# A change to a kernel

A Trainium2 kernel in Tile for eight cores. Each change is traced through the code before it is run; then its result is given, and at the end why.

## The inputs

From the reference program:

~~~python
kernel_name = 'mk_sandwich_d2_jaxref_r4_b7c72c'
~~~

The reference program's inputs, by name, type and shape, before any split over the cores:

~~~text
L0_attn_x: bfloat16 [8, 512, 512]
L0_ffn_factors: bfloat16 [8, 512, 512]
L0_ffn_bias: bfloat16 [512]
L1_attn_norm_scale: bfloat16 [512]
L1_attn_split_scale: bfloat16 [512]
L1_attn_Wq: bfloat16 [512, 512]
L1_attn_Wk: bfloat16 [128, 512]
L1_attn_Wv: bfloat16 [128, 512]
L1_attn_Wo: bfloat16 [512, 512]
L1_ffn_gate_w: bfloat16 [1408, 512]
L1_ffn_up_w: bfloat16 [1408, 512]
L1_ffn_down_w: bfloat16 [512, 1408]
L1_ffn_gate_s: bfloat16 [1408]
L1_ffn_up_s: bfloat16 [1408]
L1_ffn_down_s: bfloat16 [512]
~~~

## The kernel

This version passes the check below.

~~~python
from concourse import bass, mybir
from concourse.masks import make_identity
F32 = mybir.dt.float32
BF = mybir.dt.bfloat16
ACTF = mybir.ActivationFunctionType
OP = mybir.AluOpType
AX = mybir.AxisListType
ALL = ("core_a", "core_b", "hbm")
EPS = 1e-5
NT = 4
D = 512
def input_shard_spec():
    return {
        "L0_attn_x": (ALL, None, None),
        "L0_ffn_factors": (None, ALL, None),
        "L1_attn_Wq": (ALL, None),
        "L1_attn_Wk": (ALL, None),
        "L1_attn_Wv": (ALL, None),
        "L1_attn_Wo": (None, ALL),
        "L1_ffn_gate_w": (ALL, None),
        "L1_ffn_up_w": (ALL, None),
        "L1_ffn_down_w": (None, ALL),
        "L1_ffn_gate_s": (ALL,),
        "L1_ffn_up_s": (ALL,),
    }
def kernel(tc, ins, outs):
    nc = tc.nc
    V, S, G, T = nc.vector, nc.scalar, nc.gpsimd, nc.tensor
    RG = [list(range(8))]
    out = outs[0]
    ins = {k: v[tuple(slice(None) for _ in v.shape)] for k, v in ins.items()}
    sb_cm = tc.tile_pool(name="sb", bufs=1)
    ps_cm = tc.tile_pool(name="ps", bufs=1, space=bass.MemoryType.PSUM)
    with sb_cm as sb, ps_cm as ps:
        def acc(name):
            return ps.tile([128, 512], F32, name=name, tag="acc", bufs=6)
        def sc(name):
            return ps.tile([128, 512], F32, name=name, tag="sc", bufs=2)
        def tp(name):
            return ps.tile([128, 4, 128], BF, name=name, tag="acc", bufs=6)
        def ptile(name, shape, dt=F32, bufs=1, tag=None):
            return sb.tile(shape, dt, name=name, tag=tag or name, bufs=bufs)
        S.preload_act_table_set("natural_log_exp_and_others")
        xt = ptile("xt", [128, NT, D], BF)
        for t in range(NT):
            nc.sync.dma_start(out=xt[:, t, :], in_=ins["L0_attn_x"][0, t * 128:(t + 1) * 128, :])
        fac = ptile("fac", [128, 4, D], BF)
        for a in range(4):
            nc.sync.dma_start(out=fac[:, a, :], in_=ins["L0_ffn_factors"][2 * a:2 * a + 2].rearrange("b d e -> (b d) e"))
        vec = ptile("vec", [128, 128], BF)
        aw = ptile("aw", [128, D], BF)
        wo = ptile("wo", [128, 4, 64], BF)
        gn0 = ptile("gn0", [128, D], BF)
        gn1 = ptile("gn1", [128, D], BF)
        un0 = ptile("un0", [128, D], BF)
        un1 = ptile("un1", [128, D], BF)
        dn = ptile("dn", [128, 4, 176], BF)
        bb = ptile("bb", [128, D], BF)
        warm = ptile("warm", [128, D], BF)
        V.memset(warm[:], 0.0)
        ident = ptile("ident", [128, 128], BF)
        make_identity(nc, ident[:])
        epst = ptile("epst", [128, 1])
        V.memset(epst[:], EPS)
        avg = ptile("avg", [128, 128], BF)
        V.memset(avg[:], 1.0 / D)
        G.memset(vec[:], 0.0)
        nhalf = ptile("nhalf", [128, 1])
        G.memset(nhalf[:], -0.5)
        nc.sync.dma_start(out=vec[0:4, :], in_=ins["L1_attn_norm_scale"].rearrange("(a b) -> a b", b=128))
        nc.sync.dma_start(out=vec[4:8, :], in_=ins["L1_attn_split_scale"].rearrange("(a b) -> a b", b=128))
        nc.sync.dma_start(out=aw[0:64, :], in_=ins["L1_attn_Wq"][:, :])
        nc.sync.dma_start(out=aw[64:80, :], in_=ins["L1_attn_Wk"][:, :])
        nc.sync.dma_start(out=aw[80:96, :], in_=ins["L1_attn_Wv"][:, :])
        nc.sync.dma_start(out=vec[8:12, :], in_=ins["L1_ffn_down_s"].rearrange("(a b) -> a b", b=128))
        for i, nm in enumerate(("L1_ffn_gate_s", "L1_ffn_up_s")):
            nc.sync.dma_start(out=vec[12 + 2 * i:13 + 2 * i, :], in_=ins[nm][0:128].unsqueeze(0))
            nc.sync.dma_start(out=vec[13 + 2 * i:14 + 2 * i, 0:48], in_=ins[nm][128:176].unsqueeze(0))
        nc.sync.dma_start(out=bb[:], in_=ins["L0_ffn_bias"].unsqueeze(0).broadcast_to((128, D)))
        nc.sync.dma_start(out=wo[:], in_=ins["L1_attn_Wo"].rearrange("(b p) h -> p b h", p=128))
        nc.sync.dma_start(out=gn0[:], in_=ins["L1_ffn_gate_w"][0:128, :])
        nc.sync.dma_start(out=gn1[0:48, :], in_=ins["L1_ffn_gate_w"][128:176, :])
        nc.sync.dma_start(out=un0[:], in_=ins["L1_ffn_up_w"][0:128, :])
        nc.sync.dma_start(out=un1[0:48, :], in_=ins["L1_ffn_up_w"][128:176, :])
        nc.sync.dma_start(out=dn[:], in_=ins["L1_ffn_down_w"].rearrange("(b p) i -> p b i", p=128))
        F8 = ptile("F8", [128, 4, D], BF)
        A8 = ptile("A8", [128, 8, 4, 96], BF)
        WO8 = ptile("WO8", [128, 4, D], BF)
        GU8 = ptile("GU8", [128, 8, 4, 352], BF)
        D8 = ptile("D8", [128, 8, D], BF)
        DR8 = ptile("DR8", [128, 3, D], BF)
        OB = [ptile(f"OB{t}", [128, 8, D], BF) for t in range(NT)]
        coll = tc.collective(
            replica_groups=RG, sems=10,
            shared_outs=[F8[:], A8[:], WO8[:], GU8[:], D8[:], DR8[:]] + [o[:] for o in OB])
        cc = coll.__enter__()
        def bcast(dst, src, pat, k, sizes=None):
            inc = cc.remote_dma_broadcast_einops(dst, src, remote_sem=cc.sems[k], repeat=pat, sizes=sizes)
            cc.wait_inc(cc.sems[k], inc, acquire=[dst])
        def run(gens):
            live = [[t0, i, g] for i, (t0, g) in enumerate(gens)]
            while live:
                live.sort(key=lambda e: (e[0], e[1]))
                e = live[0]
                try:
                    e[0] += next(e[2])
                except StopIteration:
                    live.remove(e)
        def small(name, w=1, bufs=4):
            return sb.tile([128, w], F32, name=name, tag=name, bufs=bufs)
        def bn(src, name):
            st = sb.tile([128, 6], F32, name="st", tag="st", bufs=4)
            V.bn_stats(st[:], src)
            mv = small("mv_" + name, 2)
            V.bn_aggr(mv[:], st[:])
            return mv
        def pow_rstd(v, scale, name):
            a = small("pa_" + name)
            G.tensor_scalar(a[:], v, scale, EPS, OP.mult, OP.add)
            r = small("pr_" + name)
            G.tensor_tensor(r[:], a[:], nhalf[:], OP.pow)
            return r
        def act_pow(v, scale, bias, p, name):
            a = small("la_" + name)
            S.activation(a[:], v, ACTF.Ln, scale=scale, bias=bias)
            r = small("lr_" + name)
            S.activation(r[:], a[:], ACTF.Exp, scale=p)
            return r
        def center_evac(p, rows, dst, scale):
            tmp = sb.tile([128, D], BF, name="cev", tag="cev", bufs=2)
            sm = small("cevs")
            S.activation(tmp[0:rows, :], p[0:rows, :], ACTF.Copy, scale=scale, accum_out=sm[0:rows, :])
            mn = small("cevm")
            V.tensor_scalar(mn[0:rows, :], sm[0:rows, :], 1.0 / D, None, OP.mult)
            V.tensor_scalar(dst, tmp[0:rows, :], mn[0:rows, :], None, OP.subtract)
        def keep_warm(n, w=512):
            pz = sc("warmp")
            for _ in range(n):
                T.matmul(pz[:, 0:w], lhsT=warm[:, 0:128], rhs=warm[:, 0:w], start=True, stop=True)
        keep_warm(9)
        sel = ptile("sel", [128, 64], BF)
        h = ptile("h", [128, NT, D], BF)
        Sp = [acc(f"S{i}") for i in range(4)]
        hT = ptile("hT", [128, 4, 512], BF)
        m0, r0 = [], []
        def ln0(t):
            V.tensor_scalar(h[:, t, :], xt[:, t, :], m0[t][:, 0:1], r0[t][:], OP.subtract, OP.mult)
            for i in range(4):
                T.matmul(Sp[i][:], lhsT=h[:, t, i * 128:(i + 1) * 128], rhs=h[:, t, :], start=(t == 0), stop=(t == NT - 1))
        for t in range(NT):
            mv = bn(xt[:, t, :], "x")
            m0.append(mv)
            r0.append(act_pow(mv[:, 1:2], 1.0, epst[:], -0.5, "x"))
            if t == 0:
                V.tensor_tensor(sel[:], ident[:, 0:64], ident[:, 64:128], OP.add)
            if t >= 1:
                ln0(t - 1)
        pF = sc("pF")
        for a in range(4):
            T.matmul(pF[0:64, :], lhsT=sel[:], rhs=fac[:, a, :], start=(a == 0), stop=(a == 3))
        ln0(NT - 1)
        Fm = ptile("Fm", [64, D], BF)
        center_evac(pF, 64, Fm[:], 8.0 ** -0.5)
        bcast(F8[:], Fm[:], "R (k j) e -> S (R j) k e", 0, {"j": 16})
        vT = ptile("vT", [128, 16])
        nsT = ptile("nsT", [128, 4])
        Am0 = ptile("Am0", [128, 4, 96], BF)
        Am = ptile("Am", [128, 4, 96], BF)
        WT = ptile("WT", [128, 4, 512], BF)
        V1 = ptile("V1", [128, 4, 2, 65], BF)
        G.memset(V1[:, :, :, 64:65], 1.0)
        AQ = ptile("AQ", [128, 4, 4, 2, 64], BF)
        AK = ptile("AK", [128, 4, 8, 16], BF)
        def hTt(t, eng):
            p = tp("hTp")
            for j in range(4):
                T.transpose(p[:, j, :], h[:, t, j * 128:(j + 1) * 128], ident[:])
            (V.tensor_copy if eng == "v" else S.copy)(hT[:, :, t * 128:(t + 1) * 128], p[:])
        def gen_soft(i):
            nm = small("nmax")
            V.tensor_reduce(nm[:], Sp[i][:], axis=AX.X, op=OP.max, negate=True)
            yield 0.8
            P = sb.tile([128, D], BF, name="P", tag="P", bufs=3)
            Z = small("Z0")
            S.activation(P[:], Sp[i][:], ACTF.Exp, bias=nm[:], accum_out=Z[:])
            yield 0.8
            rz = small("rz0")
            V.reciprocal(rz[:], Z[:])
            dz = sb.tile([128, 128], BF, name="dz", tag="dz", bufs=3)
            V.tensor_scalar(dz[:], ident[:], rz[:], None, OP.mult)
            yield 0.4
            pw = sc("pw")
            for j in range(4):
                T.matmul(pw[:, j * 128:(j + 1) * 128], lhsT=P[:, j * 128:(j + 1) * 128], rhs=dz[:], start=True, stop=True)
            yield 0.6
            (S.copy if i % 2 == 0 else V.tensor_copy)(WT[:, :, i * 128:(i + 1) * 128], pw[:].rearrange("p (j c) -> p j c", j=4))
        def gen_hT():
            for t in range(NT):
                hTt(t, "v")
                yield 1.0
        def gen_A():
            vp = tp("vp")
            T.transpose(vp[:, 0, :], vec[:], ident[:])
            yield 0.4
            V.tensor_copy(vT[:], vp[:, 0, 0:16])
            V.tensor_tensor(nsT[:], vT[:, 0:4], vT[:, 4:8], OP.mult)
            pA = acc("pA")
            pAv = pA[:, 0:384].rearrange("p (k o) -> p k o", k=4)
            for k in range(4):
                T.matmul(pAv[:, k, :], lhsT=aw[0:96, k * 128:(k + 1) * 128], rhs=ident[0:96, 0:96], start=True, stop=True)
            yield 0.8
            V.tensor_tensor(Am0[:], pAv, nsT[:].unsqueeze(2).broadcast_to((128, 4, 96)), OP.mult)
            yield 0.8
            pC = acc("pC")
            for k in range(4):
                T.matmul(pC[:, 0:96], lhsT=avg[:], rhs=Am0[:, k, :], start=(k == 0), stop=(k == 3))
            yield 0.6
            V.tensor_tensor(Am[:], Am0[:], pC[:, 0:96].unsqueeze(1).broadcast_to((128, 4, 96)), OP.subtract)
            bcast(A8[:].rearrange("p r k o -> p r (k o)"), Am[:].rearrange("p k o -> p (k o)"), "R p f -> S p R f", 1)
            yield 0.1
        def gen_bias():
            bs = small("bs")
            S.activation(bb[:], bb[:], ACTF.Copy, accum_out=bs[:])
            bm = small("bm")
            G.tensor_scalar(bm[:], bs[:], 1.0 / D, None, OP.mult)
            G.tensor_scalar(bb[:], bb[:], bm[:], None, OP.subtract)
            yield 0.1
        def gen_AQ():
            for k in range(4):
                G.tensor_copy(AQ[:, k], A8[:, :, k, 0:64].rearrange("p (g m) o -> p m g o", g=2))
                G.tensor_copy(AK[:, k], A8[:, :, k, 64:80])
                yield 0.8
        run([(0, gen_hT()), (0.3, gen_A()), (6.0, gen_bias())] + [(1.15 * i, gen_soft(i)) for i in range(4)])
        def gen_wo():
            pW = sc("pW")
            for b in range(4):
                T.matmul(pW[0:64, b * 128:(b + 1) * 128], lhsT=wo[:, b, :], rhs=ident[:], start=True, stop=True)
            yield 0.6
            Wom = ptile("Wom", [64, D], BF)
            center_evac(pW, 64, Wom[:], 1.0)
            bcast(WO8[:], Wom[:], "R (k j) e -> S (R j) k e", 2, {"j": 16})
            yield 0.1
        GR = ptile("GR", [128, 4, 2, 3, 8, 16], BF)
        def gen_gu():
            dg = [ptile(f"dgg{i}", [128, 128], BF) for i in range(4)]
            for i in range(4):
                G.tensor_scalar(dg[i][:], ident[:], vT[:, 12 + i:13 + i], None, OP.mult)
            yield 1.0
            GUm = ptile("GUm", [128, 4, 352], BF)
            for k in range(4):
                pg = sc("pg")
                ks = slice(k * 128, (k + 1) * 128)
                T.matmul(pg[:, 0:128], lhsT=gn0[:, ks], rhs=dg[0][:], start=True, stop=True)
                T.matmul(pg[:, 176:304], lhsT=un0[:, ks], rhs=dg[2][:], start=True, stop=True)
                T.matmul(pg[:, 128:176], lhsT=gn1[0:48, ks], rhs=dg[1][0:48, 0:48], start=True, stop=True)
                T.matmul(pg[:, 304:352], lhsT=un1[0:48, ks], rhs=dg[3][0:48, 0:48], start=True, stop=True)
                yield 0.5
                S.copy(GUm[:, k, :], pg[:, 0:352])
                yield 0.7
            bcast(GU8[:].rearrange("p r k o -> p r (k o)"), GUm[:].rearrange("p k o -> p (k o)"), "R p f -> S p R f", 3)
            yield 0.1
        def gen_d():
            dd = [ptile(f"dds{i}", [128, 128], BF) for i in range(4)]
            for i in range(4):
                G.tensor_scalar(dd[i][:], ident[:], vT[:, 8 + i:9 + i], 0.5, OP.mult, OP.mult)
            yield 1.0
            Dm = ptile("Dm", [128, D], BF)
            Drm = ptile("Drm", [48, D], BF)
            for half, (rows, dst) in enumerate(((128, Dm), (48, Drm))):
                pd = sc("pd")
                for b in range(4):
                    T.matmul(pd[0:rows, b * 128:(b + 1) * 128], lhsT=dn[:, b, half * 128:half * 128 + rows], rhs=dd[b][:], start=True, stop=True)
                yield 0.5
                center_evac(pd, rows, dst[:], 1.0)
                yield 0.7
            bcast(D8[:], Dm[:], "R p f -> S p R f", 4)
            bcast(DR8[:], Drm[:], "R (k j) e -> S (R j) k e", 5, {"j": 16})
            yield 0.1
        def gen_gr():
            for k in range(4):
                for u in range(2):
                    c0 = u * 176 + 128
                    G.tensor_copy(GR[:, k, u], GU8[:, :, k, c0:c0 + 48].rearrange("p r (j c) -> p j r c", j=3))
                    yield 0.5
        x1 = ptile("x1", [128, NT, D], BF)
        x2 = ptile("x2", [128, NT, D], BF)
        hin = ptile("hin", [128, NT, D], BF)
        h2T = ptile("h2T", [128, 4, 512], BF)
        qT = ptile("qT", [128, 4, 512], BF)
        kT = ptile("kT", [128, 512], BF)
        negM, s1 = [None] * NT, [None] * NT
        def ssq(src, bias, name):
            j = sb.tile([128, D], BF, name="junk", tag="junk", bufs=3)
            q = small("ssq_" + name)
            if bias is None:
                S.activation(j[:], src, ACTF.Square, accum_out=q[:])
            else:
                S.activation(j[:], src, ACTF.Square, bias=bias, accum_out=q[:])
            return q
        def transpose4(dst, views, eng):
            p = tp("trp")
            for k in range(4):
                T.transpose(p[:, k, :], views[k], ident[:])
            if eng == "v":
                V.tensor_copy(dst, p[:])
            else:
                S.copy(dst, p[:])
        def perm(ap):
            return ap.rearrange("p (k r j) -> p r k j", k=4, j=16)
        def unperm(ap):
            return ap.rearrange("p (r k j) -> p r k j", k=4, j=16)
        def phase_a(t):
            ts = slice(t * 128, (t + 1) * 128)
            pc = acc("ctx")
            for j in range(4):
                T.matmul(pc[:], lhsT=hT[:, j, ts], rhs=WT[:, j, :], start=(j == 0), stop=(j == 3))
            yield 1.2
            mv = bn(pc[:], "c")
            yield 0.8
            r = act_pow(mv[:, 1:2], 1.0, epst[:], -0.5, "c")
            yield 0.7
            V.scalar_tensor_tensor(x1[:, t, :], pc[:], r[:], xt[:, t, :], OP.mult, OP.add)
            sh = ptile(f"sh{t}", [128, 1])
            G.tensor_scalar(sh[:], mv[:, 0:1], r[:], -1.0, OP.mult, OP.mult)
            nM = ptile(f"nM{t}", [128, 1])
            G.tensor_tensor(nM[:], sh[:], m0[t][:, 0:1], OP.subtract)
            s1[t] = sh
            negM[t] = nM
            yield 0.8
            q1 = ssq(x1[:, t, :], nM[:], "x1")
            h1T = sb.tile([128, 4, 128], BF, name="h1T", tag="h1T", bufs=2)
            h1 = sb.tile([128, D], BF, name="h1", tag="h1", bufs=2)
            V.tensor_scalar(perm(h1[:]), unperm(x1[:, t, :]), nM[:], None, OP.add)
            yield 0.4
            transpose4(h1T[:], [h1[:, k * 128:(k + 1) * 128] for k in range(4)], "v")
            yield 0.9
            sd = act_pow(q1[:], 1.0 / D, epst[:], 0.5, "s")
            e1 = small("e1")
            G.tensor_scalar(e1[:], q1[:], EPS / D, EPS * EPS, OP.mult, OP.add)
            pf = acc("ffn0")
            for k in range(4):
                T.matmul(pf[:], lhsT=h1T[:, k, :], rhs=F8[:, k, :], start=(k == 0), stop=False)
            yield 0.4
            dv = sb.tile([128, 128], BF, name="dv", tag="dv", bufs=2)
            V.tensor_scalar(dv[:], ident[:], sd[:], None, OP.mult)
            T.matmul(pf[:], lhsT=dv[:], rhs=bb[:], start=False, stop=True)
            yield 0.9
            q = ssq(pf[:], None, "f")
            r = act_pow(q[:], 1.0 / D, e1[:], -0.5, "f")
            yield 1.4
            V.scalar_tensor_tensor(x2[:, t, :], pf[:], r[:], x1[:, t, :], OP.mult, OP.add)
            yield 0.8
            q = ssq(x2[:, t, :], nM[:], "x2")
            ln = small("ln", 2)
            S.activation(ln[:, 0:1], q[:], ACTF.Ln, scale=1.0 / D)
            S.activation(ln[:, 1:2], q[:], ACTF.Ln, scale=1.0 / D, bias=epst[:])
            su = small("su", 2)
            S.activation(su[:], ln[:], ACTF.Exp, scale=0.5)
            yield 1.4
            dn2 = small("dn2", 2)
            V.scalar_tensor_tensor(dn2[:, 0:1], su[:, 1:2], 1e-8, su[:, 0:1], OP.mult, OP.add)
            rc = small("rc", 2)
            V.reciprocal(rc[:, 0:1], dn2[:, 0:1])
            h2 = sb.tile([128, D], BF, name="h2", tag="h2", bufs=2)
            V.tensor_scalar(h2[:], x2[:, t, :], rc[:, 0:1], None, OP.mult)
            S.activation(rc[:, 1:2], ln[:, 1:2], ACTF.Exp, scale=-0.5)
            G.tensor_scalar(hin[:, t, :], x2[:, t, :], nM[:], rc[:, 1:2], OP.add, OP.mult)
            yield 0.6
            transpose4(h2T[:, :, ts], [h2[:, k * 128:(k + 1) * 128] for k in range(4)], "v")
            yield 0.8
            pk = sc("pk")
            for k in range(4):
                T.matmul(pk[:, 0:128], lhsT=AK[:, k].rearrange("p r o -> p (r o)"), rhs=h2T[:, k, ts], start=(k == 0), stop=(k == 3))
            for k in range(4):
                T.matmul(pk[:, 128:256], lhsT=h2T[:, k, ts], rhs=A8[:, :, k, 80:96], start=(k == 0), stop=(k == 3))
            pq = sc("pq")
            for m in range(4):
                for k in range(4):
                    T.matmul(pq[:, m * 128:(m + 1) * 128], lhsT=AQ[:, k, m].rearrange("p g o -> p (g o)"), rhs=h2T[:, k, ts], start=(k == 0), stop=(k == 3))
            yield 0.7
            S.copy(kT[:, ts], pk[:, 0:128])
            S.copy(V1[:, t, :, 0:64], pk[:, 128:256].rearrange("p (g d) -> p g d", g=2))
            yield 0.8
            S.copy(qT[:, :, ts], pq[:].rearrange("p (m s) -> p m s", m=4))
        run([(4.2 * t, phase_a(t)) for t in range(NT)] + [(0.5, gen_AQ()), (1.0, gen_wo()), (3.0, gen_gu()), (9.0, gen_d()), (16.0, gen_gr())])
        def phase_b(s):
            ss = slice(s * 128, (s + 1) * 128)
            po = [acc(f"po{g}") for g in range(2)]
            prev = None
            def av(m, P2):
                for g in range(2):
                    for tb in range(4):
                        T.matmul(po[g][:, m * 65:(m + 1) * 65], lhsT=P2[g][:, tb, :], rhs=V1[:, tb, g, :], start=(tb == 0), stop=(tb == 3))
            for m in range(4):
                P2 = []
                pp = [sc("sT"), sc("sT")]
                for tb in range(4):
                    for g in range(2):
                        lo = g * 64
                        T.matmul(pp[g][:, tb * 128:(tb + 1) * 128], lhsT=kT[lo:lo + 64, tb * 128:(tb + 1) * 128], rhs=qT[lo:lo + 64, m, ss], start=True, stop=True)
                for g in range(2):
                    pe = sb.tile([128, 4, 128], BF, name="pe", tag="pe", bufs=4)
                    S.activation(pe[:], pp[g][:].rearrange("p (a b) -> p a b", a=4), ACTF.Exp, scale=0.125)
                    P2.append(pe)
                if prev is not None:
                    av(m - 1, prev)
                prev = P2
                yield 1.2
            av(3, prev)
            yield 0.5
            on = sb.tile([128, D], BF, name="on", tag="on", bufs=2)
            for g in range(2):
                pov = po[g][:, 0:260].rearrange("p (m d) -> p m d", m=4)
                rz = small("rz1", 4)
                V.reciprocal(rz[:], pov[:, :, 64])
                V.tensor_tensor(on[:].rearrange("p (k r j) -> p r k j", k=4, j=16)[:, g * 4:(g + 1) * 4], pov[:, :, 0:64].rearrange("p m (k j) -> p m k j", j=16), rz[:].unsqueeze(2).unsqueeze(3).broadcast_to((128, 4, 4, 16)), OP.mult)
            onv = on[:].rearrange("p (k c) -> p k c", k=4)
            yield 1.2
            oT = sb.tile([128, 4, 128], BF, name="oT", tag="oT", bufs=2)
            transpose4(oT[:], [onv[:, k] for k in range(4)], "v")
            yield 0.8
            py = acc("py")
            T.matmul(py[:], lhsT=ident[:], rhs=hin[:, s, :], start=True, stop=False)
            for k in range(4):
                T.matmul(py[:], lhsT=oT[:, k, :], rhs=WO8[:, k, :], start=False, stop=(k == 3))
            yield 1.4
            q = ssq(py[:], None, "y")
            r = pow_rstd(q[:], 1.0 / D, "y")
            yield 1.6
            x3 = sb.tile([128, D], BF, name="x3", tag="x3", bufs=2)
            V.scalar_tensor_tensor(x3[:], py[:], r[:], x2[:, s, :], OP.mult, OP.add)
            yield 0.8
            q = ssq(x3[:], negM[s][:], "x3")
            r = pow_rstd(q[:], 1.0 / D, "x3")
            yield 1.6
            z = sb.tile([128, D], BF, name="z", tag="z", bufs=2)
            V.tensor_scalar(z[:], x3[:], negM[s][:], r[:], OP.add, OP.mult)
            x3s = sb.tile([128, D], BF, name="x3s", tag="x3s", bufs=2)
            G.tensor_scalar(x3s[:], x3[:], s1[s][:], None, OP.add)
            yield 0.4
            zT = sb.tile([128, 4, 128], BF, name="zT", tag="zT", bufs=2)
            transpose4(zT[:], [z[:, k * 128:(k + 1) * 128] for k in range(4)], "v")
            yield 0.8
            hd = sb.tile([128, 11, 128], BF, name="hd", tag="hd", bufs=2)
            for n0, n1 in ((0, 4), (4, 8), (8, 11)):
                w = (n1 - n0) * 128
                pgu = [acc("pgate"), acc("pup")]
                for u in range(2):
                    for n in range(n0, n1):
                        for k in range(4):
                            if n < 8:
                                lw = GU8[:, n, k, u * 176:u * 176 + 128]
                            else:
                                lw = GR[:, k, u, n - 8].rearrange("p r c -> p (r c)")
                            T.matmul(pgu[u][:, (n - n0) * 128:(n - n0 + 1) * 128], lhsT=lw, rhs=zT[:, k, :], start=(k == 0), stop=(k == 3))
                    yield 0.3 * (n1 - n0)
                th = sb.tile([128, 512], BF, name="th", tag="th", bufs=2)
                S.activation(th[:, 0:w], pgu[0][:, 0:w], ACTF.Tanh, scale=0.5)
                a = sb.tile([128, 512], BF, name="a", tag="a", bufs=2)
                V.scalar_tensor_tensor(a[:, 0:w], th[:, 0:w], 1.0, pgu[1][:, 0:w], OP.add, OP.mult)
                V.tensor_tensor(hd[:, n0:n1, :], pgu[0][:, 0:w].rearrange("p (n s) -> p n s", s=128), a[:, 0:w].rearrange("p (n s) -> p n s", s=128), OP.mult)
                yield 0.01
            yield 1.0
            pz = acc("pz")
            for n in range(11):
                T.matmul(pz[:], lhsT=hd[:, n, :], rhs=(D8[:, n, :] if n < 8 else DR8[:, n - 8, :]), start=(n == 0), stop=(n == 10))
            yield 3.0
            q = ssq(pz[:], None, "z")
            r = pow_rstd(q[:], 1.0 / D, "z")
            yield 1.6
            ob = sb.tile([128, D], BF, name="ob", tag="ob", bufs=2)
            V.scalar_tensor_tensor(ob[:], pz[:], r[:], x3s[:], OP.mult, OP.add)
            yield 0.8
            bcast(OB[s][:], ob[:], "R p f -> S p R f", 6 + s)
            nc.sync.dma_start(out=out[:, ss, :].rearrange("r p f -> p r f"), in_=OB[s][:])
        run([(0, phase_b(0)), (5, phase_b(1)), (16, phase_b(2)), (28, phase_b(3))])
        coll.__exit__(None, None, None)
~~~

## The check

Each version is built for the chip and then run in the instruction-level simulator with its race detector on. The run must end, and the outputs must be finite and agree with the reference within bounds. A version can fail by a data race, a semaphore race, a deadlock, NaN or inf, wrong values, a read of memory that it has not written, or a refusal by the build. The simulator fills memory that was never written with NaN and refuses most reads of bytes that still belong to an earlier tile. Tile gives a tile its slot at its first write; tiles of one tag take their slots in the order in which the code first writes them, while other ready work may be reordered; a deadlock over slots is found when the kernel is built. The race detector takes semaphore waits and drains, with what follows from them, as order. Queue order serves between TensorE's matmuls and transposes, except in the row-tile case below; on another engine it does not order a compute instruction's write after an earlier compute instruction's read, whatever the distance. It also counts as data races, when nothing orders them, two engines on one PSUM bank and 32-partition quadrant, reads included; two matmuls from different row tiles of one tiling mode into one bank and quadrant; and two Pool instructions in which different Q7 cores both read or both write the same 16 partitions, the cores being counted from each operand's start partition. A wait on an engine's compute instruction covers its earlier compute instructions. Most reads of SBUF or PSUM bytes last written under another tensor's name are refused, padding included.

## Change 1, to the kernel above

~~~diff
--- before.py
+++ after.py
@@ -106,6 +106,14 @@
                     e[0] += next(e[2])
                 except StopIteration:
                     live.remove(e)
+        def low(gen, off):
+            while True:
+                with tc.high_priority(offset=-off):
+                    try:
+                        d = next(gen)
+                    except StopIteration:
+                        return
+                yield d
         def small(name, w=1, bufs=4):
             return sb.tile([128, w], F32, name=name, tag=name, bufs=bufs)
         def bn(src, name):
@@ -155,13 +163,16 @@
                 V.tensor_tensor(sel[:], ident[:, 0:64], ident[:, 64:128], OP.add)
             if t >= 1:
                 ln0(t - 1)
-        pF = sc("pF")
-        for a in range(4):
-            T.matmul(pF[0:64, :], lhsT=sel[:], rhs=fac[:, a, :], start=(a == 0), stop=(a == 3))
         ln0(NT - 1)
-        Fm = ptile("Fm", [64, D], BF)
-        center_evac(pF, 64, Fm[:], 8.0 ** -0.5)
-        bcast(F8[:], Fm[:], "R (k j) e -> S (R j) k e", 0, {"j": 16})
+        def gen_F():
+            pF = sc("pF")
+            for a in range(4):
+                T.matmul(pF[0:64, :], lhsT=sel[:], rhs=fac[:, a, :], start=(a == 0), stop=(a == 3))
+            yield 1.0
+            Fm = ptile("Fm", [64, D], BF)
+            center_evac(pF, 64, Fm[:], 8.0 ** -0.5)
+            bcast(F8[:], Fm[:], "R (k j) e -> S (R j) k e", 0, {"j": 16})
+            yield 0.1
         vT = ptile("vT", [128, 16])
         nsT = ptile("nsT", [128, 4])
         Am0 = ptile("Am0", [128, 4, 96], BF)
@@ -180,13 +191,13 @@
             nm = small("nmax")
             V.tensor_reduce(nm[:], Sp[i][:], axis=AX.X, op=OP.max, negate=True)
             yield 0.8
-            P = sb.tile([128, D], BF, name="P", tag="P", bufs=3)
+            P = sb.tile([128, D], BF, name="P", tag="P", bufs=4)
             Z = small("Z0")
             S.activation(P[:], Sp[i][:], ACTF.Exp, bias=nm[:], accum_out=Z[:])
             yield 0.8
             rz = small("rz0")
             V.reciprocal(rz[:], Z[:])
-            dz = sb.tile([128, 128], BF, name="dz", tag="dz", bufs=3)
+            dz = sb.tile([128, 128], BF, name="dz", tag="dz", bufs=4)
             V.tensor_scalar(dz[:], ident[:], rz[:], None, OP.mult)
             yield 0.4
             pw = sc("pw")
@@ -230,7 +241,10 @@
                 G.tensor_copy(AQ[:, k], A8[:, :, k, 0:64].rearrange("p (g m) o -> p m g o", g=2))
                 G.tensor_copy(AK[:, k], A8[:, :, k, 64:80])
                 yield 0.8
-        run([(0, gen_hT()), (0.3, gen_A()), (6.0, gen_bias())] + [(1.15 * i, gen_soft(i)) for i in range(4)])
+        for i in range(4):
+            for _ in gen_soft(i):
+                pass
+        run([(0, gen_F()), (0.4, gen_hT()), (1.0, gen_A()), (6.0, gen_bias())])
         def gen_wo():
             pW = sc("pW")
             for b in range(4):
@@ -319,11 +333,11 @@
             yield 0.8
             r = act_pow(mv[:, 1:2], 1.0, epst[:], -0.5, "c")
             yield 0.7
+            sh = ptile(f"sh{t}", [128, 1])
+            V.tensor_scalar(sh[:], mv[:, 0:1], r[:], -1.0, OP.mult, OP.mult)
+            nM = ptile(f"nM{t}", [128, 1])
+            V.tensor_tensor(nM[:], sh[:], m0[t][:, 0:1], OP.subtract)
             V.scalar_tensor_tensor(x1[:, t, :], pc[:], r[:], xt[:, t, :], OP.mult, OP.add)
-            sh = ptile(f"sh{t}", [128, 1])
-            G.tensor_scalar(sh[:], mv[:, 0:1], r[:], -1.0, OP.mult, OP.mult)
-            nM = ptile(f"nM{t}", [128, 1])
-            G.tensor_tensor(nM[:], sh[:], m0[t][:, 0:1], OP.subtract)
             s1[t] = sh
             negM[t] = nM
             yield 0.8
@@ -382,7 +396,7 @@
             S.copy(V1[:, t, :, 0:64], pk[:, 128:256].rearrange("p (g d) -> p g d", g=2))
             yield 0.8
             S.copy(qT[:, :, ts], pq[:].rearrange("p (m s) -> p m s", m=4))
-        run([(4.2 * t, phase_a(t)) for t in range(NT)] + [(0.5, gen_AQ()), (1.0, gen_wo()), (3.0, gen_gu()), (9.0, gen_d()), (16.0, gen_gr())])
+        run([(3.0 * t, phase_a(t)) for t in range(NT)] + [(0.5, gen_AQ()), (1.0, low(gen_wo(), 120)), (3.0, low(gen_gu(), 120)), (9.0, low(gen_d(), 60)), (14.0, low(gen_gr(), 60))])
         def phase_b(s):
             ss = slice(s * 128, (s + 1) * 128)
             po = [acc(f"po{g}") for g in range(2)]
~~~

### Trace

1. Hunks in order.
- `low(gen, off)` wraps each step of a generator in `tc.high_priority(offset=-off)`.
- The pF matmuls, `center_evac` and the F8 broadcast (`cc.sems[0]`, sc tag, cev/cevs tags) move into `gen_F`; `ln0(NT - 1)` now comes earlier.
- Tags P and dz go from 3 to 4 slots.
- The four `gen_soft` run back to back, then `run` takes gen_F at 0, gen_hT at 0.4, gen_A at 1.0, gen_bias at 6.0.
- `sh` and `nM` in phase_a move from GpSimd to VectorE, ahead of the x1 write.
- The second `run` uses spacing 3.0, wraps gen_wo, gen_gu, gen_d and gen_gr in `low`, and starts gen_gr at 14.0.

2. Does `low` keep generator semantics? `next(gen)` runs inside the `with`, and `yield d` stands outside it, so no priority context stays open while another generator runs. StopIteration leads to `return` through the context exit, and the outer `run` then removes the entry. Instructions of one step carry a later priority; data dependencies are recorded at tracing and do not change. How the builder takes a negative offset is not in the printed lines, so the verdict does not rest on it.

3. Are names available for the moved F code? `sel` is written at t == 0 of the earlier loop; `fac` comes from its four DMAs. Fm is written by `center_evac` before the broadcast. F8 is first read by phase_a in the second `run`, which starts after the first `run` has exhausted gen_F. The `bcast` with `acquire=[dst]` is therefore before every F8 read in code. The semaphore index stays 0, used once; A8 uses 1, WO8 2, GU8 3, D8 4, DR8 5, OB 6 to 9. No index is shared, so a reordering of broadcasts by priority lets no increment meet another's wait.

4. Does the sequential softmax have its inputs? WT is created before `gen_soft` is driven. Sp[i] gets its last matmul in `ln0(NT - 1)`, now ahead of the loop. Each gen_soft reads Sp[i] for the max and the Exp, then writes one pw. For pw the sc tag order is warmp, pw0, pw1, pw2, pw3, pF. At pw1 the warmp tile has had all its matmuls; at pw2, pw0 has already been copied by `S.copy` in code; at pF, pw2 has been copied. Every evacuation precedes the write that needs its slot, so that part closes.

5. acc in the first `run`: Sp takes four of six. All Sp reads now lie before the first `tp("hTp")`. hTp tiles are written and evacuated in one step; vp spans 1.0 to 1.4, pA 1.4 to 2.2 or so, and pC follows. The live count stays at two or fewer against six. The read of `vec` in gen_A still follows its memset and DMAs.

6. P and dz: four tiles each of 1024 and 256 bytes per partition, one more of each, 1280 bytes growth. The large tiles (OB 32768, GU8 22528, D8 8192, x1, x2 and hin 12288 together, and so on) come to roughly 150 to 175 KiB, far below 208 KiB.

7. Are the new VectorE operands legal? `V.tensor_scalar(sh[:], mv[:, 0:1], r[:], -1.0, OP.mult, OP.mult)` takes a fp32 [128,1] tensor, a pointer scalar and an immediate, all at partition 0. `V.tensor_tensor(nM[:], sh[:], m0[t][:, 0:1], OP.subtract)` has two SBUF inputs, both starting in quadrant 0, so the Trainium skill's page on VectorE gives no held or hang pair here. The same page warns that a [P,1] result read by the next Vector instruction is stale without a semaphore; Tile records the RAW from `sh` to `nM` and generates the wait. The value is the same formula, -mean·rstd minus m0.
m0 tiles: tag mv_x, four slots for four tiles, so they are still live here.

8. phase_a with spacing 3.0, traced for t = 0: pc at 0, bn 1.2, r 2.0, x1 2.7 (pc free), q1/h1 3.5, transpose 3.9, pf 4.8, dv 5.2, ssq 6.1, x2 7.5 (pf free), ssq 8.3, h2 9.7, transpose 10.3, pk/pq 11.1, kT and V1 copies 11.8, qT copy 12.6. t = 1 is 3.0 later, t = 3 is 9.0 later. pc of t = 2 (6.0 to 8.7) overlaps pf of t = 0 (to 7.5) and pf of t = 1 from 7.8; with a transient trp that is three of six acc slots.

9. Two-slot tags: h1 3.5 to 3.9, h1T 3.9 to 4.8, dv within 5.2, h2 9.7 to 10.3; each lives under 3.0, so one tile is live at a time. The small tags are written once per t with four slots. cevs gets F, wo and two from gen_d: four. junk has no reader, so its three slots free at the write.

10. sc in the second run: pW 1.0 to 1.6; pg at 4.0, 5.2, 6.4, 7.6, each copied 0.5 later; first pd 10.0 to 10.5; pk and pq at 11.1; second pd at 11.2. Question: at 11.2 both slots hold pk and pq, whose copies come later in code; can that lock? The second pd's matmuls need a slot from pk or pq. The kT, V1 and qT copies read only pk or pq and write SBUF, needing nothing from pd. Those ScalarE copies are ready work and may be placed ahead of the pd evacuation. There is no cycle. The next pair is at 14.1, after pq of t = 0 (12.6) and pd (11.7). For t = 1, 2, 3 the spans 14.1 to 15.6, 17.1 to 18.6 and 20.1 to 21.6 do not overlap.

11. Does lower priority create a cycle? pW or pg written late makes pk wait in tag order, but pW needs only `wo` and `ident`, pg needs dg, gn and un; none waits on pk, so the wait ends. The reverse also holds: pk needs AK, A8 and h2T, none of which comes from sc tiles after it.

12. gen_gr at 14.0 reads GU8. gen_gu ends with its broadcast at 8.8, so the broadcast is before the first `G.tensor_copy(GR...)` in code. WO8, D8, DR8 and GR are read only in phase_b. dg and dd read vT, complete in the first run. bb is rewritten in gen_bias, before phase_a reads it.

13. PSUM sharing: each tile has its own bank (8 in all), and Tile orders engine pairs inside it. `pF[0:64]` and its evacuation keep their shapes. GpSimd loses two operations and gets no new operand.

14. Weighing: no fault was found. The riskiest new access is the second pd against pk/pq under the lowered priority; `S.copy(kT[:, ts], pk[:, 0:128])` depends on no pd tile and closes it. A remaining doubt is the builder's handling of the negative offset around broadcasts. The forecast is a pass, with a deadlock at build as the next likely result.

Verdict before the run: it passes the check (chance of passing: 82 in 100).

### Result

The version passed the check.

## Why change 1 passed

A near version read memory that it had not written, or went out of bounds:

~~~text
concourse.bass_interp.WorkerFailure: Worker process crashed during simulation: 1 (exit code 1), 2 (exit code 1), 3 (exit code 1), 4 (exit code 1), 5 (exit code 1), 6 (exit code 1), 7 (exit code 1), 8 (exit code 1)
Worker 1 raised RuntimeError: Attempt to read data for sbuf tensor AK_242 (id: 58) accessed memory that's uninitialized
(The other workers' errors are in this exception's `raised`, and on stderr.)
~~~

From that version to this one:

~~~diff
--- before.py
+++ after.py
@@ -107,4 +107,12 @@
                 except StopIteration:
                     live.remove(e)
+        def low(gen, off):
+            while True:
+                with tc.high_priority(offset=-off):
+                    try:
+                        d = next(gen)
+                    except StopIteration:
+                        return
+                yield d
         def small(name, w=1, bufs=4):
             return sb.tile([128, w], F32, name=name, tag=name, bufs=bufs)
@@ -389,5 +397,5 @@
             yield 0.8
             S.copy(qT[:, :, ts], pq[:].rearrange("p (m s) -> p m s", m=4))
-        run([(3.0 * t, phase_a(t)) for t in range(NT)] + [(30.0, gen_AQ()), (31.0, gen_wo()), (33.0, gen_gu()), (39.0, gen_d()), (46.0, gen_gr())])
+        run([(3.0 * t, phase_a(t)) for t in range(NT)] + [(0.5, gen_AQ()), (1.0, low(gen_wo(), 120)), (3.0, low(gen_gu(), 120)), (9.0, low(gen_d(), 60)), (14.0, low(gen_gr(), 60))])
         def phase_b(s):
             ss = slice(s * 128, (s + 1) * 128)
~~~

It could most easily have broken at `AK`. phase_a(0) reads it for `pk`, and the only writer is `G.tensor_copy(AK[:, k], A8[:, :, k, 64:80])` in `gen_AQ`. `run` traces steps by start time plus yields, and Tile records dependencies as instructions are traced, so a reader traced before its writer gets no wait on it.

The yields before `pk` sum to 11.1. In this version `(0.5, gen_AQ())` writes `AK` and `AQ` at 0.5, 1.3, 2.1 and 2.9, so all four trips precede that read.

The near version had `(30.0, gen_AQ())`. The four `pk` reads fall at 11.1, 14.1, 17.1 and 20.1, all before 30, so nothing had written `AK`. That is the message: `AK_242 ... accessed memory that's uninitialized`. `AQ`, read next for `pq`, has the same fault there, but the message names only AK.

The side work may start late in trace order only if its readers are later still. `WO8`, `D8`, `DR8` and `GR` are read only in `phase_b`, traced after this `run` is exhausted. `GU8` is also read by `gen_gr`, at 14.0 here, after `gen_gu` broadcasts it at 8.8 (46.0 and 38.8 in the near version). `low` replaces the late start times for these by a priority offset, which leaves the traced order alone; `gen_AQ` is not wrapped and starts early.

On a chip. No chip run of this version is shown, and a pass in the simulator leaves that open.

The trace in hindsight. The forecast was right, but no step timed `gen_AQ` against the `pk` read. Step 11 names AK and tests only slots, and step 12 covers GU8, GR and the phase_b buffers. Step 8's 11.1 is the number that, set beside 2.9, closes it.

Step 6 is false: "roughly 150 to 175 KiB, far below 208 KiB". The printed tiles of at least 1 KiB, with their slots, already add up to more than 189 KiB; the growth of 1280 bytes is right, and the build accepted it.

The pass settles step 10's slot question (second `pd` against `pk` and `pq`) and step 14's doubt about the negative offset for this build. Step 10's "may be placed ahead" rests on the check's rule that other ready work may be reordered.

To carry over. When generators are interleaved by start time, sum the yields to every first read and check that the writer's steps are traced earlier. A priority offset can defer work without moving it in that order, whereas a later start time moves it.
